# A change to a kernel

A Trainium2 kernel in Tile. Each change is traced through the code before it is run; then its result is given, and at the end why.

## The inputs

From the reference program:

~~~python
kernel_name = 'mk_adj_preln_d2_adj_512_5e125e'
~~~

The reference program's inputs, by name, type and shape:

~~~text
x: float32 [128, 128, 512]
adj: float32 [128, 128, 128]
L0_gnn_W1: float32 [1024, 512]
L0_gnn_b1: float32 [1024]
L0_gnn_gamma: float32 [1024]
L0_gnn_beta: float32 [1024]
L0_gnn_W2: float32 [512, 1024]
L0_gnn_b2: float32 [512]
L1_gnn_W: float32 [512, 1024]
~~~

## The kernel

This version passes the check below.

~~~python
from contextlib import ExitStack
import concourse.bass as bass
import concourse.tile as tile
from concourse import mybir
from concourse._compat import with_exitstack
FP = mybir.dt.float32
FR = mybir.dt.float32r
AF = mybir.ActivationFunctionType
ALU = mybir.AluOpType
AX = mybir.AxisListType
PSUM = bass.MemoryType.PSUM
DRAM = bass.MemoryType.DRAM
EPS_LN = 1e-5
EPS_DEG = 1e-6
TINY = 1.1754943508222875e-38
DOWN = 1.0 - 2.0**-13
ONE_UP = 1.0 + 2.0**-12
@with_exitstack
def gnn_kernel(
    ctx: ExitStack,
    tc: tile.TileContext,
    x: bass.AP,
    adj: bass.AP,
    w1t: bass.AP,
    b1: bass.AP,
    gamma: bass.AP,
    beta: bass.AP,
    w2t: bass.AP,
    b2: bass.AP,
    wt: bass.AP,
    out: bass.AP,
):
    nc = tc.nc
    N, C, D = x.shape
    DH = w1t.shape[1]
    P = 128
    B = 32
    Q = P // B
    KD, KH = D // P, DH // P
    assert C == P and D == 512 and DH == 2 * D
    ADD, SUB, MUL, MAX, AND = ALU.add, ALU.subtract, ALU.mult, ALU.max, ALU.bitwise_and
    copy = nc.scalar.activation
    HALVES = slice(0, 512), slice(512, 1024)
    const = ctx.enter_context(tc.tile_pool(name="const", bufs=1))
    pool = ctx.enter_context(tc.tile_pool(name="pool", bufs=1))
    dram = ctx.enter_context(tc.tile_pool(name="dram", bufs=3, space=DRAM))
    psum = ctx.enter_context(tc.tile_pool(name="psum", bufs=6, space=PSUM))
    def bank(name):
        return psum.tile([P, 512], FP, tag="w", name=name)
    def small_bank(name):
        return psum.tile([P, 512], FP, tag="n", name=name, bufs=2)
    b1_bc = const.tile([P, DH], FP, name="b1_bc")
    b2_bc = const.tile([P, D], FP, name="b2_bc")
    c0 = const.tile([P, D], FP, name="c0")
    gb = const.tile([P, 2, KH], FP, name="gb")
    eps = const.tile([P, 1], FP, name="eps")
    nc.vector.memset(eps, EPS_LN)
    def parts(tag):
        return {m: const.tile([P, KH, 512], FP, name=tag + m) for m in "hld"}
    w1, w2, w3 = parts("w1"), parts("w2"), parts("w3")
    RAW = {}
    class Chunks:
        def __init__(self, w, k, n, tag):
            self.raw = pool.tile([P, n, 512], FP, tag=tag, name="raw")
            self.h, self.l, self.d = (w[m][:, k : k + n].bitcast(FR) for m in "hld")
        def high(self):
            copy(self.h, self.raw, AF.Copy, scale=DOWN)
        def low(self, eng):
            eng.tensor_tensor(self.l, self.raw, self.h, SUB)
        def scale(self, eng=nc.scalar):
            if eng is nc.scalar:
                copy(self.l, self.l, AF.Copy, scale=4096.0)
            else:
                eng.tensor_scalar(self.l, self.l, 4096.0, None, MUL)
        def rest(self, eng):
            eng.tensor_tensor(self.d, self.l, self.h, SUB)
        def split(self, eng):
            self.high()
            self.low(eng)
            self.scale(nc.vector)
            self.rest(eng)
    def load_w1(half, i, queue):
        src = w1t.rearrange("(k p) h -> p k h", p=P)
        c = RAW[1, half, i] = Chunks(w1, KD * half + 2 * i, 2, ("r", "t1", "t2", "t3")[2 * half + i])
        queue.dma_start(out=c.raw, in_=src[:, 2 * i : 2 * i + 2, HALVES[half]])
    W2_TILES = {6: (1, "h1"), 7: (1, "h2"), 0: (1, "h3"), 1: (1, "A"), 2: (2, "t1"), 4: (2, "t2")}
    def load_w2(k):
        n, tag = W2_TILES[k]
        c = RAW[2, k] = Chunks(w2, k, n, tag)
        for j in range(Q):
            nc.sync.dma_start(
                out=c.raw[B * j : B * (j + 1)],
                in_=w2t.rearrange("(j k a) o -> j a k o", j=Q, a=B)[j, :, k : k + n])
    def scale_w2(k):
        for i in range(W2_TILES[k][0]):
            t = RAW[2, k].raw[:, i, :]
            nc.vector.tensor_scalar(t, t, vector_of(1, k + i), None, MUL)
    def load_w3(c, tag):
        src = wt.rearrange("(n j k a) o -> n j a k o", n=2, j=Q, a=B)
        RAW[3, c] = r = Chunks(w3, c, 1, tag)
        for j in range(Q):
            nc.sync.dma_start(out=r.raw[B * j : B * (j + 1), 0], in_=src[1 - c // KD, j, :, c % KD])
    def load_bias(dst, src):
        nc.sync.dma_start(out=dst, in_=src.partition_broadcast(P))
    def load_affine():
        for j in range(Q):
            for i, v in enumerate((beta, gamma)):
                nc.gpsimd.dma_start(
                    out=gb[B * j : B * (j + 1), i].rearrange("a (l m) -> a l m", m=2),
                    in_=v.rearrange("(l a) (j m) -> j a l m", a=B, j=Q)[j])
    def vector_of(i, k):
        c = 2 * (k % 4) + k // 4
        return gb[:, i, c : c + 1]
    BETA = {}
    def beta_row(k):
        if not BETA:
            BETA[0] = small_bank("pc")
        n = W2_TILES[k][0]
        for i in range(n):
            nc.tensor.matmul(BETA[0], vector_of(0, k + i).to_broadcast([P, P]), RAW[2, k].raw[:, i, :],
                             start=(k + i == 6), stop=(k + i == 5))
    def beta_out():
        nc.vector.tensor_copy(c0, BETA[0])
    X, ADJ, ADJB, ANT = {}, {}, {}, {}
    def load_blocks(dst, src, queue=nc.sync):
        for j in range(Q):
            queue.dma_start(
                out=dst[B * j : B * (j + 1)].rearrange("b (i a) -> b i a", a=B),
                in_=src.rearrange("(i b) (j a) -> j b i a", b=B, a=B)[j],
            )
    def load_x(g):
        X[g] = pool.tile([P, D], FP, tag="x", name="x_t", bufs=6)
        nc.sync.dma_start(out=X[g], in_=x[g])
    def load_adj(g):
        ADJ[g] = pool.tile([P, P], FP, tag="adj", name="adj_t")
        nc.sync.dma_start(out=ADJ[g], in_=adj[g])
    def load_adjb(g, queue=nc.sync):
        ADJB[g] = pool.tile([P, P], FP, tag="adjb", name="adjb", bufs=2)
        load_blocks(ADJB[g], adj[g], queue)
    NM, SD, RS = {}, {}, {}
    def centre(key, sums, width):
        NM[key] = nm = pool.tile([P, 1], FP, tag=f"nm{key[0]}", name="nm", bufs=2)
        copy(nm, sums, AF.Copy, scale=-1.0 / width)
    def spread(key, src, junk, width):
        ss = pool.tile([P, 1], FP, tag=f"ss{key[0]}", name="ss", bufs=2)
        copy(junk, src, AF.Square, bias=NM[key], accum_out=ss)
        SD[key] = sd = pool.tile([P, 1], FP, tag=f"sd{key[0]}", name="sd", bufs=2)
        copy(sd, ss, AF.Sqrt, bias=eps, scale=1.0 / width)
    def sums(key, src, junk, width, func=AF.Identity):
        sm = pool.tile([P, 1], FP, tag=f"sm{key[0]}", name="sm", bufs=2)
        copy(junk, src, func, accum_out=sm)
        centre(key, sm, width)
    def scales(g, kind):
        key = kind, g
        RS[key] = rs = pool.tile([P, 2], FP, tag=f"rs{kind}", name="rs", bufs=2)
        nc.vector.reciprocal(rs[:, 0:1], SD.pop(key))
        nc.vector.tensor_tensor(rs[:, 1:2], NM.pop(key), rs[:, 0:1], MUL)
    def normalise(key, dst, src, func):
        rs = RS.pop(key)
        copy(dst, src, func, bias=rs[:, 1:2], scale=rs[:, 0:1])
    SB, HT, S, DN, H0, Z, PZ = ({} for _ in range(7))
    def mean_operator(g):
        a = ADJ.pop(g)
        deg = pool.tile([P, 1], FP, tag="deg", name="deg", bufs=2)
        nc.vector.tensor_reduce(deg, a, AX.X, ADD)
        nc.vector.tensor_scalar(deg, deg, EPS_DEG, None, MAX)
        nc.vector.reciprocal(deg, deg)
        nc.vector.tensor_scalar(a, a, deg, None, MUL)
        ADJ[g] = a
    def mean_out(g):
        ANT[g] = trip_out(ADJ.pop(g), "an")
    def mean_in(g):
        d = ANT[g]
        ANT[g] = pool.tile([P, P], FP, tag="anb", name="anb")
        load_blocks(ANT[g], d)
    def mean_transpose(g):
        anb = ANT[g]
        ANT[g] = pool.tile([P, P], FP, tag="ant", name="ant", bufs=4)
        nc.vector.transpose(ANT[g], anb)
    def incidence(g):
        HT[g] = at = pool.tile([P, P], FP, tag="ht", name="adjt")
        nc.vector.transpose(at, ADJB.pop(g))
        SB[g] = sb = pool.tile([P, P + 1], FP, tag="sb", name="sb")
        nc.vector.tensor_copy(sb[:, P : P + 1], at[:, 0:1])
        nc.vector.tensor_scalar(at, at, 0.0, None, ALU.not_equal)
        cnt = pool.tile([P, 1], FP, tag="cnt", name="cnt", bufs=2)
        nc.vector.tensor_reduce(cnt, at, AX.X, ADD)
        nc.vector.tensor_scalar(cnt, cnt, 1.0, None, MAX)
        nc.vector.reciprocal(cnt, cnt)
        nc.vector.tensor_scalar(sb[:, :P], at, cnt, None, MUL)
    def node_matrix(g):
        ps = small_bank("ps_s")
        nc.tensor.matmul(ps[:, : P + 1], HT.pop(g), SB.pop(g), start=True, stop=True)
        S[g] = pool.tile([P, P], FP, tag="s", name="s", bufs=4)
        copy(S[g], ps[:, :P], AF.Copy)
        inv = pool.tile([P, 1], FP, tag="inv", name="inv", bufs=2)
        w = ps[:, P : P + 1]
        nc.vector.tensor_scalar(inv, w, TINY, None, MAX)
        nc.vector.reciprocal(inv, inv)
        DN[g] = dn = pool.tile([P, 2], FP, tag="dinv", name="dinv", bufs=6)
        nc.vector.scalar_tensor_tensor(dn[:, 0:1], w, 0.0, inv, ALU.is_gt, MUL)
        nc.vector.tensor_scalar(dn[:, 1:2], dn[:, 0:1], ONE_UP, None, MUL)
    def x_sums(g):
        H0[g] = pool.tile([P, D], FP, tag="B", name="h0")
        sums((1, g), X[g], H0[g], D)
        spread((1, g), X[g], H0[g], D)
    def x_norm(g):
        normalise((1, g), H0[g], X[g], AF.Relu)
    def residual(g, eng=nc.gpsimd):
        eng.tensor_tensor(X[g], X[g], H0[g], ADD)
        eng.tensor_tensor(X[g], X[g], b2_bc, ADD)
    def conv1_nodes(g):
        PZ[g] = z = small_bank("pz")
        for k in range(KD):
            nc.tensor.matmul(z[:, k * P : (k + 1) * P], H0[g][:, k * P : (k + 1) * P], S[g],
                             start=True, stop=True)
    def conv1_high(g):
        Z[g] = z = pool.tile([P, 3, KD, P], FP, tag="z", name="z")
        h, l, d = (z[:, i].rearrange("p k c -> p (k c)").bitcast(FR) for i in range(3))
        pz = PZ.pop(g)
        copy(h, pz, AF.Copy, scale=DOWN)
        def low():
            nc.vector.tensor_tensor(l, pz, h, SUB)
        def rest():
            nc.vector.scalar_tensor_tensor(d, h, 2.0**-12, l, MUL, SUB)
        PZ[g] = low, rest
    def conv1_low(g):
        PZ[g][0]()
    def conv1_rest(g):
        PZ.pop(g)[1]()
        z = Z[g].bitcast(FR)
        Z[g] = [lambda k, i=i: z[:, i, k, :] for i in range(3)]
    def product(left, w, k0, kk, main, name, between=None):
        wr = [w[m].bitcast(FR) for m in "hld"]
        pm, pd = bank(name + "m"), bank(name + "d")
        for i in range(2):
            for k in range(kk):
                nc.tensor.matmul(pm, left[i](k), wr[i][:, k0 + k, :], start=(i == 0 and k == 0),
                                 stop=(i == 1 and k == kk - 1))
        main(pm)
        if between:
            between()
        for k in range(kk):
            nc.tensor.matmul(pd, left[2](k), wr[2][:, k0 + k, :], start=(k == 0),
                             stop=(k == kk - 1), skip_group_check=True)
        return pd
    R, PR, NT, N_LEFT, G, PG, PY, H3, H3T, H_LEFT, GB, PB, OP = ({} for _ in range(13))
    def conv1_weights(g, half):
        if half == 0:
            R[g] = pool.tile([P, DH], FP, tag="r", name="r")
        cols = HALVES[half]
        r, dn = R[g][:, cols], DN[g]
        PR[g, half] = product(Z[g], w1, KD * half, KD,
                              lambda pm: copy(r, pm, AF.Copy, scale=dn[:, 1:2]), "r")
    def conv1_out(g, half):
        cols = HALVES[half]
        r, dn = R[g][:, cols], DN[g]
        nc.vector.scalar_tensor_tensor(r, PR.pop((g, half)), dn[:, 0:1], r, MUL, ADD)
        nc.gpsimd.tensor_tensor(r, r, b1_bc[:, cols], ADD)
    def inner_sums(g):
        sums((2, g), R[g], R[g], DH, AF.Relu)
        spread((2, g), R[g], pool.tile([P, DH], mybir.dt.bfloat16, tag="hbt", name="junk"), DH)
    def inner_norm(g):
        normalise((2, g), R[g], R[g], AF.Identity)
    def trip_out(src, name):
        d = dram.tile(list(src.shape), FP, tag=name + "d", name=name + "_scratch")
        nc.sync.dma_start(out=d, in_=src)
        return d
    def trip_in(d, tag, name):
        width = d.shape[1]
        t = pool.tile([P, Q, width // P, B], FP, tag=tag, name=name + "b")
        for j in range(Q):
            nc.sync.dma_start(out=t[B * j : B * (j + 1)].rearrange("b i k a -> b i (k a)"),
                              in_=d.rearrange("(i b) (j e) -> j b i e", b=B, j=Q)[j])
        return t
    def turned(t, tag, name):
        nt = pool.tile([P, t.shape[2], P], FP, tag=tag, name=name + "t")
        nc.vector.transpose(nt.rearrange("p k (i b) -> p k i b", b=B),
                            t.rearrange("p i k a -> p k i a"))
        return nt
    def inner_out(g):
        NT[g] = trip_out(R.pop(g), "n")
    def inner_in(g):
        NT[g] = trip_in(NT[g], "t2", "n")
    SPLIT = {}
    def split_high(key, a, tags):
        h, l, d = ([list(a.shape), FP, tag, key[0] + m] for tag, m in zip(tags, "hld"))
        def part(shape, dtype, tag, name):
            return pool.tile(shape, dtype, tag=tag, name=name).bitcast(FR)
        h = part(*h)
        copy(h, a, AF.Copy, scale=DOWN)
        def low():
            SPLIT[key] = part(*l)
            nc.gpsimd.tensor_tensor(SPLIT[key], a, h, SUB)
        def rest():
            low = SPLIT.pop(key)
            t = part(*d)
            nc.vector.scalar_tensor_tensor(t, h, 2.0**-12, low, MUL, SUB)
            return [lambda k, v=v: v[:, k, :] for v in (h, low, t)]
        return low, rest
    def inner_turn(g):
        NT[g] = turned(NT[g], "t1", "n")
    def inner_high(g):
        NT[g] = split_high(("n", g), NT[g], ("t3", "t2", "t1"))
    def inner_low(g):
        NT[g][0]()
    def inner_rest(g):
        N_LEFT[g] = NT.pop(g)[1]()
    def conv2_weights(g, between):
        PG[g] = product(N_LEFT.pop(g), w2, 0, KH, lambda pm: PY.update({g: pm}), "g", between)
    def conv2_main(g):
        G[g] = t = pool.tile([P, D], FP, tag="A", name="g")
        copy(t, PY.pop(g), AF.Copy, scale=ONE_UP)
    def conv2_weights_out(g):
        nc.vector.tensor_tensor(G[g], PG.pop(g), G[g], ADD)
    def conv2_bias(g):
        nc.gpsimd.tensor_tensor(G[g], G[g], c0, ADD)
    def conv2_nodes(g):
        PY[g] = py = small_bank("py")
        nc.tensor.matmul(py, S.pop(g), G.pop(g), start=True, stop=True)
    def conv2_out(g):
        nc.vector.scalar_tensor_tensor(X[g], PY.pop(g), DN.pop(g)[:, 0:1], X[g], MUL, ADD)
    def layer1_sums(g):
        H3[g] = pool.tile([P, D], FP, tag="A", name="h3")
        sums((3, g), X[g], H3[g], D)
        spread((3, g), X[g], H3[g], D)
    def layer1_norm(g):
        normalise((3, g), H3[g], X[g], AF.Relu)
    def layer1_trip_out(g):
        H3T[g] = trip_out(H3.pop(g), "h")
    def layer1_trip_in(g):
        H3T[g] = trip_in(H3T[g], "hbt", "h")
    def layer1_turn(g):
        H3T[g] = turned(H3T[g], "h1", "h")
    def layer1_high(g):
        H3T[g] = split_high(("h", g), H3T[g], ("h2", "h3", "h1"))
    def layer1_low(g):
        H3T[g][0]()
    def layer1_rest(g):
        H_LEFT[g] = H3T.pop(g)[1]()
    def layer1_mean(g):
        GB[g] = t = pool.tile([P, D], FP, tag="B", name="gb_t")
        PB[g] = product(H_LEFT[g], w3, 0, KD,
                        lambda pm: copy(t, pm, AF.Copy, scale=ONE_UP), "b")
    def layer1_mean_out(g):
        nc.vector.tensor_tensor(GB[g], PB.pop(g), GB[g], ADD)
    def layer1_self(g):
        OP[g] = product(H_LEFT.pop(g), w3, KD, KD, lambda pm: PB.update({g: pm}), "a")
    def layer1_self_main(g):
        o = pool.tile([P, D], FP, tag="A", name="o")
        copy(o, PB.pop(g), AF.Copy, scale=ONE_UP)
        OP[g] = o, OP[g]
    def aggregate(g):
        nc.tensor.matmul(OP[g][1], ANT.pop(g), GB.pop(g), start=False, stop=True,
                         skip_group_check=True)
    def finish(g):
        o, pd = OP.pop(g)
        nc.vector.tensor_tensor(o, pd, o, ADD)
        nc.vector.scalar_tensor_tensor(X[g], o, 0.0, X[g], MAX, ADD)
        nc.sync.dma_start(out=out[g], in_=X.pop(g))
    def step(s, extra={}):
        def do(f, g, *a):
            if 0 <= g < N:
                f(g, *a)
            for x in extra.get(f.__name__ + "".join(map(str, a)), ()):
                x()
        def between():
            do(aggregate, s - 3)
        do(layer1_low, s - 3)
        do(conv2_bias, s - 2)
        do(conv1_weights, s, 0)
        do(conv1_out, s, 0)
        do(layer1_rest, s - 3)
        do(residual, s + 1)
        do(mean_operator, s)
        do(mean_out, s)
        do(conv1_weights, s, 1)
        do(conv1_out, s, 1)
        do(conv2_nodes, s - 2)
        do(conv2_out, s - 2)
        do(inner_turn, s - 1)
        do(conv1_nodes, s + 1)
        do(layer1_sums, s - 2)
        do(inner_high, s - 1)
        do(inner_low, s - 1)
        do(scales, s - 2, 3)
        do(mean_in, s)
        do(conv1_high, s + 1)
        do(layer1_mean, s - 3)
        do(layer1_norm, s - 2)
        do(layer1_trip_out, s - 2)
        do(conv1_low, s + 1)
        do(conv1_rest, s + 1)
        do(layer1_mean_out, s - 3)
        do(layer1_self, s - 3)
        do(inner_sums, s)
        do(inner_rest, s - 1)
        do(layer1_trip_in, s - 2)
        do(layer1_self_main, s - 3)
        do(scales, s, 2)
        do(incidence, s + 2)
        do(inner_norm, s)
        do(inner_out, s)
        if 0 <= s - 1 < N:
            conv2_weights(s - 1, between)
        else:
            between()
        do(finish, s - 3)
        do(load_adjb, s + 4)
        do(load_adj, s + 1)
        do(inner_in, s)
        do(load_x, s + 3)
        do(x_sums, s + 2)
        do(layer1_turn, s - 2)
        do(scales, s + 2, 1)
        do(conv2_main, s - 1)
        do(x_norm, s + 2)
        do(conv2_weights_out, s - 1)
        do(layer1_high, s - 2)
        do(mean_transpose, s)
        do(node_matrix, s + 2)
    def head():
        copy(eps_root, eps, AF.Sqrt)
        load_x(0)
        load_adjb(0, nc.scalar)
        for half in range(2):
            for i in range(2):
                load_w1(half, i, nc.sync)
        load_affine()
        load_bias(b1_bc, b1)
        load_adjb(1)
        load_x(1)
        load_bias(b2_bc, b2)
        for k in (6, 7, 0, 1):
            load_w2(k)
        load_adj(0)
        x_sums(0)
        incidence(0)
        scales(0, 1)
        RAW[1, 0, 0].high()
        x_norm(0)
        node_matrix(0)
        RAW[1, 0, 1].high()
        RAW[1, 0, 0].low(nc.vector)
        RAW[1, 0, 1].low(nc.gpsimd)
        conv1_nodes(0)
        RAW[1, 0, 0].scale()
        conv1_high(0)
        RAW[1, 0, 1].scale()
        conv1_low(0)
        conv1_rest(0)
        RAW[1, 0, 0].rest(nc.vector)
        RAW[1, 0, 1].rest(nc.gpsimd)
        RAW[1, 1, 0].high()
        RAW[1, 1, 1].high()
        RAW[1, 1, 0].low(nc.vector)
        RAW[1, 1, 1].low(nc.gpsimd)
        RAW[1, 1, 0].scale()
        conv1_weights(0, 0)
        RAW[1, 1, 1].scale()
        RAW[1, 1, 0].rest(nc.vector)
        RAW[1, 1, 1].rest(nc.gpsimd)
        residual(0, nc.vector)
        conv1_out(0, 0)
        load_x(2)
        load_w2(2)
        load_w2(4)
        incidence(1)
        x_sums(1)
        conv1_weights(0, 1)
        node_matrix(1)
        scales(1, 1)
        x_norm(1)
        conv1_out(0, 1)
        load_adjb(2)
        load_adjb(3)
        incidence(2)
        for k in (6, 7, 0, 1):
            beta_row(k)
        conv1_nodes(1)
        conv1_high(1)
        for k in (2, 4):
            beta_row(k)
        for k in (6, 7, 0, 1):
            scale_w2(k)
        inner_sums(0)
        conv1_low(1)
        conv1_rest(1)
        residual(1, nc.vector)
        scales(0, 2)
        inner_norm(0)
        inner_out(0)
        for k in (2, 4):
            scale_w2(k)
        beta_out()
        node_matrix(2)
        for k in W2_TILES:
            RAW[2, k].high()
            RAW[2, k].low(nc.vector)
            RAW[2, k].scale(nc.vector)
            if k != 4:
                RAW[2, k].rest(nc.gpsimd)
        mean_operator(0)
        inner_in(0)
        mean_out(0)
        load_x(3)
        load_adjb(4)
        conv1_weights(1, 0)
        conv1_out(1, 0)
        x_sums(2)
        conv1_weights(1, 1)
        scales(2, 1)
        x_norm(2)
        conv1_out(1, 1)
        inner_turn(0)
        inner_high(0)
        inner_low(0)
        conv1_nodes(2)
        conv1_high(2)
        RAW[2, 4].rest(nc.vector)
        inner_rest(0)
        conv2_weights(0, lambda: None)
        inner_sums(1)
        conv1_low(2)
        conv1_rest(2)
        incidence(3)
        node_matrix(3)
        scales(1, 2)
        inner_norm(1)
        inner_out(1)
        load_adj(1)
        mean_in(0)
        for c, tag in zip(range(3), ("h1", "h2", "h3")):
            load_w3(c, tag)
        residual(2)
        conv2_main(0)
        conv2_weights_out(0)
        mean_operator(1)
        mean_out(1)
        x_sums(3)
        scales(3, 1)
        x_norm(3)
        inner_in(1)
        mean_in(1)
        load_adj(2)
        load_x(4)
        load_adjb(5)
        mean_transpose(0)
        mean_transpose(1)
    eps_root = const.tile([P, 1], FP, name="eps_root")
    with tc.manual_schedule():
        def load(*cs):
            return [lambda c=c, t=t: load_w3(c, t) for c, t in zip(cs, ("h1", "h2", "h3"))]
        def split(*cs):
            return [lambda c=c: RAW[3, c].split(nc.vector) for c in cs]
        head()
        step(2, {
            "conv1_out0": split(0, 1, 2) + load(3, 4, 5),
            "inner_low": split(3, 4, 5) + load(6, 7),
            "inner_rest": split(6, 7),
        })
        for s in range(3, N + 3):
            step(s)
_OUT = ((128, 128, 512), "float32")
def kernel(x, adj, L0_gnn_W1, L0_gnn_b1, L0_gnn_gamma, L0_gnn_beta, L0_gnn_W2, L0_gnn_b2, L1_gnn_W):
    import numpy as np
    import concourse.bacc as bacc
    from concourse.bass_utils import run_bass_kernel_spmd
    given = {
        "x": np.asarray(x),
        "adj": np.asarray(adj),
        "w1t": np.asarray(L0_gnn_W1).T,
        "b1": np.asarray(L0_gnn_b1),
        "gamma": np.asarray(L0_gnn_gamma).reshape(-1, 128).T,
        "beta": np.asarray(L0_gnn_beta).reshape(-1, 128).T,
        "w2t": np.asarray(L0_gnn_W2).T,
        "b2": np.asarray(L0_gnn_b2),
        "wt": np.asarray(L1_gnn_W).T,
    }
    nc = bacc.Bacc("TRN2", target_bir_lowering=False, num_devices=1)
    arrays, args = {}, []
    for name, a in given.items():
        a = np.ascontiguousarray(a)
        arrays[f"in_{name}_dram"] = a
        args.append(nc.dram_tensor(f"in_{name}_dram", a.shape, mybir.dt.from_np(a.dtype), kind="ExternalInput").ap())
    shape, dtype = _OUT
    args.append(nc.dram_tensor("out_dram", shape, mybir.dt.from_np(np.dtype(dtype)), kind="ExternalOutput").ap())
    with tile.TileContext(nc) as tc:
        gnn_kernel(tc, *args)
    r = run_bass_kernel_spmd(nc, [arrays], core_ids=[0])
    return r.results[0]["out_dram"]
~~~

## The check

Each version is built for the chip and then run in the instruction-level simulator with its race detector on. The run must end, and the outputs must be finite and agree with the reference within bounds. A version can fail by a data race, a semaphore race, a deadlock, NaN or inf, wrong values, a read of memory that it has not written, or a refusal by the build. The simulator fills memory that was never written with NaN and refuses most reads of bytes that still belong to an earlier tile. Tile gives a tile its slot at its first write; tiles of one tag take their slots in the order in which the code first writes them, while other ready work may be reordered; a deadlock over slots is found when the kernel is built.

## Change 1, to the kernel above

~~~diff
--- before.py
+++ after.py
@@ -523,8 +523,6 @@
         inner_sums(1)
         conv1_low(2)
         conv1_rest(2)
-        incidence(3)
-        node_matrix(3)
         scales(1, 2)
         inner_norm(1)
         inner_out(1)
@@ -533,6 +531,8 @@
         for c, tag in zip(range(3), ("h1", "h2", "h3")):
             load_w3(c, tag)
         residual(2)
+        incidence(3)
+        node_matrix(3)
         conv2_main(0)
         conv2_weights_out(0)
         mean_operator(1)
@@ -546,7 +546,6 @@
         load_x(4)
         load_adjb(5)
         mean_transpose(0)
-        mean_transpose(1)
     eps_root = const.tile([P, 1], FP, name="eps_root")
     with tc.manual_schedule():
         def load(*cs):
@@ -555,9 +554,9 @@
             return [lambda c=c: RAW[3, c].split(nc.vector) for c in cs]
         head()
         step(2, {
-            "conv1_out0": split(0, 1, 2) + load(3, 4, 5),
-            "inner_low": split(3, 4, 5) + load(6, 7),
-            "inner_rest": split(6, 7),
+            "inner_low": split(0, 1, 2) + load(3, 4, 5) + [lambda: mean_transpose(1)],
+            "inner_rest": split(3, 4, 5) + load(6, 7),
+            "x_norm": split(6, 7),
         })
         for s in range(3, N + 3):
             step(s)
~~~

### Trace

1. The diff, hunk by hunk.
 - Hunk 1 removes `incidence(3)` and `node_matrix(3)` from before `scales(1, 2)` (tags adjb, ht, sb, cnt, PSUM tag n, s, inv, dinv).
 - Hunk 2 puts both after `residual(2)`.
 - Hunk 3 drops `mean_transpose(1)` from the head (tags anb, ant).
 - Hunk 4 changes the extras of `step(2)`. Splits of w3 chunks 0-2, the load of 3-5 and `mean_transpose(1)` go to `inner_low`. Splits of 3-5 and the load of 6, 7 go to `inner_rest`. Splits of 6, 7 go to `x_norm`. Tags h1, h2, h3 have one buffer each.

2. Moved `incidence(3)`: could a load need its slot too early? adjb has `bufs=2`. Tile 4 takes the slot of tile 2, read by `incidence(2)` far earlier. Tile 5 takes the slot of tile 3, and `load_adjb(5)` is still written after the moved `incidence(3)`. The sync queue is not held by any reader that depends on it.

3. Moved `node_matrix(3)`: tag n has two banks. Between the old and new place, `scales`, `inner_norm`, `inner_out`, `load_adj`, `mean_in`, `load_w3` and `residual` take no n bank, so the order of first writes stays as it was. `S` has four buffers and `S[3]` is the fourth, so it waits for nobody. `HT[3]` and `SB[3]` are read by that matmul alone. `S[3]` is first needed by `conv1_nodes(3)` in `step(2)`, which is later.

4. `mean_transpose(1)`: is anb overwritten before it is read? anb has one buffer. In the head `mean_in(1)` waits on sync for `mean_transpose(0)`, a vector instruction that needs only tile 0's data; sync and vector are different queues, so it is satisfied. The next anb tile comes from `mean_in(2)`, written in `step(2)` after `scales, s - 2, 3`, hence after the `inner_low` extras. `ANT[1]` is consumed by `aggregate(1)` in step 4. This closes.

5. Chunks 0-2: they were loaded in the head into h1, h2, h3. Their split now runs after `inner_low(1)`, and `load(3, 4, 5)` follows in the same list. `inner_turn(1)` and `inner_high(1)` use t1, t3 and t2, none of them an h tag. Chunks 3-5 are split after `inner_rest(1)`, then `load(6, 7)` refills h1 with chunk 6 and h2 with chunk 7, by `zip(cs, ("h1", "h2", "h3"))`. Each reader is written before the next writer here.

6. Chunks 6 and 7: which other tiles of h1 and h2 are written before their split? The key "x_norm" matches `do(x_norm, s + 2)` in `step(2)`, since `f.__name__` with no arguments is "x_norm". The tail of the step reads `do(layer1_turn, s - 2)`, `do(scales, s + 2, 1)`, `do(conv2_main, s - 1)`, `do(x_norm, s + 2)`. With s=2 the first is `layer1_turn(0)`, which is in range and executes.

7. `layer1_turn(0)` calls `turned(H3T[g], "h1", "h")`: it creates a new h1 tile whose first write is `nc.vector.transpose(nt...)`. h1 has one slot, held by the raw tile of chunk 6. That tile is released only after all its accessors: the loading DMAs, `copy(self.h, self.raw, ...)` on ScalarE, and `eng.tensor_tensor(self.l, self.raw, self.h, SUB)` on VectorE. Both compute readers come from the x_norm extras, after the transpose.

8. Can the order escape this as in step 4? There the waiting instruction was a sync DMA and the reader sat on vector. Here the waiting transpose and the releasing `low(nc.vector)` are both on vector. The block is under `tc.manual_schedule()`, so the vector order is the written one, and the Trainium skill describes the VectorE queue as strict FIFO. The transpose waits for the subtract, and the subtract sits behind the transpose. The old place of the chunk 6 split, `inner_rest`, preceded `layer1_turn`; the new one does not.

9. Chunk 7 in h2: `layer1_high(0)` takes h2 after `x_norm`, so h2 alone would close. Step 3's first reads of w3 in `layer1_mean(0)` also come after all splits, so values would have been right had the queue moved on.

10. Forecast: the moves of incidence, node matrix and `mean_transpose(1)` hold. The h1 slot makes a cycle on one queue, certain under the written order, and it should be reported when slots are assigned in the build, before any data is computed. The one reservation is whether the manual schedule could lift the split above the transpose.

Verdict before the run: it deadlocks (chance of passing: 4 in 100).

### Result

The version deadlocked.

~~~text
DeadlockException: Deadlock detected!
Tile ht_805 (needed by I-806, InstStreamTranspose from kernel.py::278) is waiting for a slot of tag 'h1' of pool 'pool' (bufs=1); all of that tag's slots are held by raw_725.
If the tiles on a line above must be live at the same time, raise bufs= for their tag or give some of them another tag.
  line 587, in kernel: with tile.TileContext(nc) as tc:
~~~

## Trying a fix

Steps 7 and 8 of the trace found this fault: ht_805 is the `h1` tile of `layer1_turn(0)`, I-806 its transpose, and raw_725 chunk 6. This repair puts both chunk readers before that transpose; `x_sums` is the latest key that does.

~~~diff
--- before.py
+++ after.py
@@ -557,5 +557,5 @@
             "inner_low": split(0, 1, 2) + load(3, 4, 5) + [lambda: mean_transpose(1)],
             "inner_rest": split(3, 4, 5) + load(6, 7),
-            "x_norm": split(6, 7),
+            "x_sums": split(6, 7),
         })
         for s in range(3, N + 3):
~~~

In `step(2)` the extras of `x_sums` run after `load(6, 7)` and directly before `layer1_turn(0)`. The copy and subtract that release chunk 6 then precede the transpose, and chunk 7 is free before `layer1_high(0)` takes `h2`. No tile or buffer is added, and w3 is still complete before step 3. The remaining risk is a second cycle from the other moves that the first message hid; tracing the sync, vector and scalar orders shows none. Chance of passing: 93 in 100.

The patched version passed the check.

The run confirms that no slot cycle is left and that the values pass in the simulator; the patched version was not run on a chip. The patch cures the fault for the check. It gives up only the placement of `split(6, 7)` behind `layer1_turn`, `scales`, `conv2_main` and `x_norm`; the other moves stay, though no run tested them one by one. The key `load_x` would also precede the transpose.

## Why change 1 failed

A one-slot tag serves tiles in the order of their first writes, and the next first write needs every reader of the old tile to be done. When such a reader is written later on the same in-order queue, neither can run. The rule comes from the check's text and from `tc.manual_schedule()`. Before the change, `"inner_rest": split(6, 7)` protected these lines, because `do(inner_rest, s - 1)` stands above `do(layer1_turn, s - 2)`.

On a chip. The build stops while the instructions are being ordered, so no program exists and nothing reaches a chip.

The trace in hindsight. The forecast was right, and steps 6 to 8 decided it. Step 3 has a false clause, harmless to the verdict: "`HT[3]` and `SB[3]` are read by that matmul alone". The HT tile is `at`, which `incidence` itself also reads, in `tensor_copy`, `tensor_reduce` and `tensor_scalar`. The result settles the reservation in step 10: the schedule did not lift the split above the transpose. The patched version keeps the moves of `incidence(3)`, `node_matrix(3)` and `mean_transpose(1)`, and its pass supports steps 2 to 4 in their verdict.

To carry over. When work that frees a one-slot tag is moved to a later hook in a manually ordered step, list every first write of that tag between the old and new place. If any reader of the tile that holds the slot stands behind such a write on the same in-order queue, or depends on work that does, the build deadlocks. A reader on another queue is harmless if neither it nor the work ahead of it on that queue depends on anything behind the write, as step 4 shows for `mean_in(1)` and `mean_transpose(0)`.
